# A change to a kernel

A Trainium2 kernel in raw Bass. Each change is traced through the code before it is run; then its result is given, and at the end why.

## The inputs

From the reference program:

~~~python
kernel_name = 'mk_metaformer_d2_conv_nchw256_r2_0f2673'
~~~

The reference program's inputs, by name, type and shape:

~~~text
x: float32 [2, 128, 48, 48]
L0_conv_qkv_w: float32 [384]
L0_conv_qkv_b: float32 [384]
L0_conv_out_w: float32 [128, 128]
L0_conv_pos_table: float32 [225, 8]
L0_ffn_router_w: float32 [8, 128]
L0_ffn_w1: float32 [8, 128, 128]
L0_ffn_b1: float32 [8, 128]
L0_ffn_w2: float32 [8, 128, 128]
L0_ffn_b2: float32 [8, 128]
L1_conv_W1: float32 [1, 1, 9, 1, 1]
L1_conv_W2: float32 [32, 1, 9, 9]
L1_conv_conv1_w: float32 [32, 128]
L1_conv_conv1_b: float32 [32]
L1_conv_conv2_w: float32 [128, 32]
L1_conv_conv2_b: float32 [128]
L1_conv_gn1_g: float32 [32]
L1_conv_gn1_b: float32 [32]
L1_conv_gnm_g: float32 [32]
L1_conv_gnm_b: float32 [32]
L1_conv_gn2_g: float32 [128]
L1_conv_gn2_b: float32 [128]
L1_ffn_gate_w: float32 [128, 16]
L1_ffn_gate_b: float32 [16]
L1_ffn_w1: float32 [16, 128, 256]
L1_ffn_w2: float32 [16, 128, 256]
L1_ffn_w3: float32 [16, 256, 128]
~~~

## The kernel

This version passes the check below. Parts that the changes do not touch are left out, as marked.

~~~python
import concourse.bass as bass
from concourse import mybir
from contextlib import ExitStack
def metaformer_program(nc, x_tok, params, consts, pos_bias, out_wT, conv1_wT, conv2_wT, w2_rows, w1_conv,
                       router_wT, gate_wT, gate_b, moe0_w1, moe0_w2, moe0_b1, moe0_b2, moe1_w12, moe1_w3, pad_rows, out):
    fp32 = mybir.dt.float32
    i32 = mybir.dt.int32
    ALU = mybir.AluOpType
    ACT = mybir.ActivationFunctionType
    AX = mybir.AxisListType.X
    ds = bass.ds
    P = 128
    NB = 2
    IMG = 48
    NT = IMG * IMG
    TT = NT // P
# ... lines 17 to 24 left out
    TG = 3
    NG = TT // TG
    EX = (8, 16)
    RING = 4
    GW = 1
    BITS = 4
    J = -(-((2 * NT + (P - 1) * EX[1]) // P) // RING) * RING
    WORDS = J // RING
    EMAX = max(EX)
# ... lines 34 to 37 left out
    XR = P + 2
# ... lines 39 to 41 left out
    HALF = NT // 4 // 2
    KX, KA = 9, 3
    names = {}
    ctx = ExitStack()
    with ctx:
        def sb(name, shape, dt=fp32):
            return ctx.enter_context(nc.sbuf_tensor(name, shape, dt))
        def S(name):
            if name not in names:
                names[name] = ctx.enter_context(nc.semaphore(name))
            return names[name]
        banks = [ctx.enter_context(nc.psum_tensor(f"bank{i}", [P, 512], fp32)) for i in range(8)]
# ... lines 54 to 57 left out
        XT = [sb(f"residual{b}", [P, TT, P]) for b in range(NB)]
        TNR = [sb(f"normed{b}", [P, TT, XR]) for b in range(NB)]
        TN = [a[:, :, 0:P] for a in TNR]
        QY = [sb(f"qy{b}", [P, NT]) for b in range(NB)]
# ... lines 62 to 75 left out
        CM = [sb(f"chan_major{b}", [P, NT]) for b in range(NB)]
        o = 2 * HALF
        HC = [sb("conv_mid", [P, 2, HALF]), moe0[:, 0:o].rearrange("p (h n) -> p h n", n=HALF)]
        HP = [sb("conv_padded", [P, CB, CX]), moe0[:, o:o + CB * CX].rearrange("p (a x) -> p a x", x=CX)]
# ... lines 80 to 88 left out
        TOEP = sb("toeplitz", [P, KA * KX, P])
        CON = sb("consts", [P, 5 * P + HEADS // 2 + 2 + 32 + 7 * 32 + EMAX + J + TT + RING + TT])
        IDN, TRI, ONE, G2, G8 = (CON[:, k * P:(k + 1) * P] for k in range(5))
# ... lines 92 to 99 left out
        (QW, QB, KW, KB, VW, VB, C1B, N1G, N1B, NMG, NMB, C2B, N2G, N2B) = (PRM[:, k:k + 1] for k in range(14))
# ... lines 101 to 110 left out
        RW = [sb("router_w", [P, EX[0]]), sb("gate_w", [P, EX[1]])]
        GB = sb("gate_b", [P, EX[1]])
# ... lines 113 to 117 left out
        RT = sb("route", [P, 6, EMAX * TT])
        RS = sb("route_small", [P, 8, EMAX])
# ... lines 120 to 122 left out
        EPK = [sb(f"experts_of_tiles{b}", [P, WORDS], i32) for b in range(NB)]
# ... lines 124 to 141 left out
        o = EX[1] * 512
        HB = [big[:, o + k * DG:o + (k + 1) * DG] for k in range(DRING)]
        XG = [big[:, o + h * RING * XR:o + (h + 1) * RING * XR].rearrange("p (r c) -> p r c", c=XR) for h in range(2)]
        XS = [XG[h][:, r, 0:P] for h in range(2) for r in range(RING)]
# ... lines 146 to 151 stand in the diff
            return a[:, :].rearrange("p (r w h q) -> p r w h q", w=HW_, h=2, q=Q)[:, wy, :, hf, :]
        def attend(step, n):
            def at(k):
                b, s = divmod(n - k, STEPS)
                return (n - k, b, s // 2) if 0 <= b < NB else None
            step(n % 2, at)
        block = ctx.enter_context(nc.Block())
        def groups(kind, *where):
            return [(kind, *where, g) for g in range(NG)]
        def every(start, step, pieces):
            return [(start + int(k * step), piece) for k, piece in enumerate(pieces)]
        def taps(b, first, last):
            return [("XT", b, m, min(m + 3, last)) for m in range(first, last, 3)]
        def normed(*ln):
            return [("LN", *ln), ("SQ", *ln), ("LV", *ln), *groups("LT", *ln)]
        def choice(l, b, first, last):
            return [("RC", l, b, k) for k in range(first, last)]
        def routing(l, b):
            return [*normed("LR", l, b), *groups("RT", l, b), ("LG", l, b), ("RC", l, b, 0), ("RE", l, b)]
# ... lines 171 to 178 left out
        def tiles(first, last):
            return [("MT", t) for t in range(first, last)]
        half, shared = DN // 2, NB * STEPS
        KEYS_FIRST, QUERIES_FIRST = [0, 2, 4], [1, 3, 5]
        order = [*groups("ST", 0), ("LN", "LNA", 0), ("SQ", "LNA", 0), ("PRE",), ("LV", "LNA", 0), *groups("LT", "LNA", 0)]
        order += [*groups("LNA", 0), *[("KE", 0, g) for g in KEYS_FIRST + QUERIES_FIRST], *[("QE", 0, g) for g in QUERIES_FIRST + KEYS_FIRST]]
        order += [("EDGE", 0), *groups("ST", 1), ("LN", "LNA", 1), ("SQ", "LNA", 1), ("LV", "LNA", 1)]
        order += beside("A", 0, shared + 8, [
            *every(0, 1, groups("LT", "LNA", 1)), *every(4, 3, groups("LNA", 1)), *every(4, 3, groups("KE", 1)), (20, ("EDGE", 1)),
            *every(12, 4, groups("YA", 0)), *every(13, 4, groups("YS", 0)),
            (34, ("LN", "LR", 0, 0)), (34, ("SQ", "LR", 0, 0)), (35, ("LV", "LR", 0, 0)), *every(36, 1, groups("LT", "LR", 0, 0)),
            *every(37, 1.5, groups("RT", 0, 0)), (46, ("LG", 0, 0)), (47, ("RC", 0, 0, 0)), (47, ("RE", 0, 0)), *every(48, 1, choice(0, 0, 1, 6)),
            (53, ("RX", 0)), *every(36, 4, groups("YA", 1)[:5]), *every(37, 4, groups("YS", 1)[:5])])
        order += [("TO",), ("YA", 1, NG - 1), ("YS", 1, NG - 1), ("LN", "LR", 0, 1)]
# ... lines 193 to 217 stand in the diff
            return [g for g in gns if g[1] == 0].index(ph)
        normed_by = {"LNA": ("LNA",), "XG": ("XL",), "RT": ("LR",)}
        first_a, last_a = order.index(("A", 0)), order.index(("A", shared + 7))
        in_attention = [first_a < order.index(ph) < last_a for ph in group_no]
        t_banks = []
        for n, inside in enumerate(in_attention):
            t_banks.append(n if n < NG else 0 if inside else 1 - t_banks[-1])
        t_turn = [t_banks[NG:n].count(k) for n, k in enumerate(t_banks)]
# ... lines 226 to 234 stand in the diff
            k = on_act(*ph)
            eng.wait_ge(S("ln_done_act" if k else "ln_done_dve"), lt_of[k].index(ph) + 1)
        def ln_wait_all(eng, *ln):
            for k in (False, True):
                mine = [g for g in range(NG) if on_act(*ln, g) == k]
                if mine:
                    ln_wait(eng, *ln, mine[-1])
        def t_bank(n):
            return banks[t_banks[n]]
        def t_wait_full(eng, n):
            eng.wait_ge(S("t_full"), n + 1)
        def t_wait_read(eng, n):
            eng.wait_ge(S(f"t_read{t_banks[n]}"), t_turn[n] + 1)
        def t_wait_bank(eng, n):
            if t_turn[n]:
                eng.wait_ge(S(f"t_read{t_banks[n]}"), t_turn[n])
            if n >= behind_attention:
                eng.wait_ge(S("attn_y"), NB * NW)
        def t_wait_all_read(eng, *ph):
            last = [group_no[(*ph, g)] for g in range(NG)]
            for k in sorted({t_banks[n] for n in last}):
                t_wait_read(eng, max(n for n in last if t_banks[n] == k))
        def t_read(ins, n):
            ins.then_inc(S(f"t_read{t_banks[n]}"), 1)
        def normed_group(pe, *ph):
            kind, *where, b, g = ph
            ln_wait(pe, *normed_by[kind], *where, b, g)
            pe_group(pe, group_no[ph], [TN[b][:, g * TG + k, :] for k in range(TG)])
        def pe_group(pe, n, srcs):
            t_wait_bank(pe, n)
            for k, a in enumerate(srcs):
                ins = nc.tensor.transpose(t_bank(n)[:, k * P:(k + 1) * P], a, IDN)
            ins.then_inc(S("t_full"), 1)
        C1 = ((6, 7), (2, 3))
        TAP = ((6, 7), (4, 5))
# ... lines 270 to 275 stand in the diff
            return banks[{"XC": C1, "XM": TAP, "XU": UP}[name][b][0]][:, DG:DG + 2]
        def through_buffer(h):
            return (J // RING + 1 - h) // 2
        def ring_turn(b, q):
# ... lines 280 to 284 left out
        def run(**phases):
            for name, *where in order:
                if name in phases:
                    phases[name](*where)
        def tile_groups(eng, b, step, lag, experts=True):
            E = EX[1]
# ... lines 291 to 318 left out
        def tile_steps(eng, step):
            E, words, top = EX[1], EPK[0], 2 ** (BITS * RING) - 1
# ... lines 321 to 335 left out
        def _(sp):
# ... lines 337 to 372 left out
            def values(n):
                b, s = divmod(n, STEPS)
                row, hf = divmod(s, 2)
# ... lines 376 to 454 left out
            sp.wait_ge(S("out_stored"), 16 * NB * NG)
        @block.gpsimd
        def _(pool):
# ... lines 458 to 460 left out
            def toeplitz():
                pool.wait_ge(S("consts_in"), 64)
                for b in range(NB):
                    nc.gpsimd.tensor_scalar(TNR[b][:, :, P], HOME, 1.0, None, ALU.mult).then_inc(S("homes_set"), 1)
                    nc.gpsimd.tensor_scalar(NEXT[b][:, :, 0], HOME, float(TG), None, ALU.add).then_inc(S("homes_set"), 1)
                pool.wait_ge(S("small_in"), 16 * 7)
# ... lines 467 to 471 left out
                for j in range(1, 7):
                    nc.gpsimd.tensor_scalar(BND[:, :], DJ[:, 32 * j:32 * j + 32], W1C[:, j + 1:j + 2], None, ALU.mult).then_inc(S("band"), 1)
                    pool.wait_ge(S("band"), 2 * j)
                    nc.gpsimd.tensor_tensor(BAND[:, :], BAND[:, :], BND[:, :], ALU.add).then_inc(S("band"), 1)
                    pool.wait_ge(S("band"), 2 * j + 1)
                for r in range(4):
                    blk = TOEP[32 * r:32 * r + 32, KX + KX // 2, 32 * r:32 * r + 32]
                    nc.gpsimd.tensor_tensor(blk, blk, BAND[32 * r:32 * r + 32, :], ALU.add).then_inc(S("toeplitz"), 1)
                    pool.wait_ge(S("toeplitz"), r + 1)
            def queries(n, b, row):
                if n % STEPS == 0:
                    pool.wait_ge(S("consts_in"), 64)
                    pool.wait_ge(S("q_ready"), NG * (b + 1))
# ... lines 485 to 490 left out
            def shift(n):
# ... lines 492 to 494 left out
                nc.gpsimd.tensor_tensor(sb_, sb_, MXS[:, hf, :].unsqueeze(2).broadcast_to([P, HW_, KEYS]), ALU.subtract).then_inc(S("shifted"), 1)
            def norm(n):
# ... lines 497 to 502 left out
                nc.gpsimd.tensor_tensor(pn, pe_, RRC[:, hf, :].unsqueeze(2).broadcast_to([P, HW_, KEYS]), ALU.mult).then_inc(S("probs"), 1)
            def att(hf, at):
# ... lines 505 to 511 left out
                if at(-2):
                    queries(*at(-2))
            def add_normed(*ph):
                *ln, g = ph
# ... lines 516 to 525 stand in the diff
                nc.gpsimd.tensor_tensor(gv[:, 9:10], gv[:, 5:6], EXPO[:, 0:1], ALU.pow).then_inc(S("gn_root"), 1)
            def dense(n):
                if n < DN:
                    k = n // 4
                    pool.wait_ge(S("gelu"), n + 1)
                    if n % 4 == 0:
                        pool.wait_ge(S(f"gates{k % 3}"), 16 * (k // 3 + 1))
                    nc.gpsimd.tensor_tensor(HB[n % DRING], HB[n % DRING], GB_[k % 3][:, n % 4, :], ALU.mult).then_inc(S("gated"), 1)
            def pad(b):
                if b == 1:
# ... lines 536 to 541 stand in the diff
                pool.wait_ge(S(f"sorted_zero{b}"), 16 * (J // RING))
                half = TT // 2
                def rows(k, t, done):
                    nc.gpsimd.indirect_dma_start(xs_dram[b], bass.IndirectOffsetOnAxis(ap=POS[b][:, k, t:t + 1], axis=0),
# ... lines 546 to 555 left out
            def send_back(b, j):
                if 0 <= j < J:
                    k = ring_turn(b, j // RING)[1]
                    if j % RING == 0:
                        pool.wait_ge(S("tails_read"), b * (J // RING) + j // RING + 1)
# ... lines 561 to 567 stand in the diff
            def scores(n, b, row):
                hf = n % 2
                if n == STEPS:
                    t_wait_all_read(pe, "LNA", b)
# ... lines 572 to 610 left out
            def att(hf, at):
# ... lines 612 to 621 left out
            def attended(b, g):
                pe.wait_ge(S("attn_y"), b * NW + 2 * g + 2)
                pe_group(pe, group_no[("YA", b, g)], [QY[b][:, (g * TG + k) * P:(g * TG + k + 1) * P] for k in range(TG)])
            def logits(l, b):
                E, n = EX[l], group_no[("LG", l, b)]
                if l == 0 and b == 0:
                    pe.wait_ge(S("small_in"), 16 * 7)
                t_wait_all_read(pe, "RT", l, b)
                t_wait_bank(pe, n)
# ... lines 631 to 636 stand in the diff
                t_wait_bank(pe, n)
                c = COMB[:, :, :, :].rearrange("p g e t -> p (g e t)")
                nc.tensor.transpose(t_bank(n)[:, 0:P], c[:, 0:P], IDN)
                nc.tensor.transpose(t_bank(n)[0:NG * ROWS - P, P:2 * P], c[:, P:NG * ROWS], IDN).then_inc(S("t_full"), 1)
            def dense(n):
                def hid(n):
# ... lines 643 to 647 left out
                    if e == 0:
                        t_wait_read(pe, group_no[("RT", 0, b, g)])
# ... lines 650 to 653 left out
                def ym(n):
# ... lines 655 to 658 left out
                    if e == 0:
                        if g == 0:
                            pe.wait_ge(S(f"comb_rows{b}"), 16)
# ... lines 662 to 673 left out
            def route_b(b):
                E = EX[1]
                pe.wait_ge(S("chosen"), b + 1)
                nc.tensor.matmul(banks[PREFIX[b][0]][:, 0:TT * E], TRI, RT[:, 5, 0:TT * E], start=True, stop=True)
                nc.tensor.matmul(banks[PREFIX[b][1]][:, 0:TT * E], ONE, RT[:, 5, 0:TT * E], start=True, stop=True).then_inc(S("prefix"), 1)
            def tile_step(b):
                def tx(j, r, h):
# ... lines 681 to 688 left out
                    nc.tensor.transpose(banks[ROW_BANK[r % 2]][:, 0:P], XS[h * RING + r], IDN).then_inc(S("x_transposed"), 1)
# ... lines 690 to 717 left out
            def first_moe(t):
                if t == 0:
                    pe.wait_ge(S("moe1_in"), 16 * (1 + EX[1] // 2))
# ... lines 721 to 723 left out
            def moe(b):
                pe.wait_ge(S(f"experts{b}"), 1)
                tile_groups(pe, b, tile_step(b), 4)
            def group_stats(name, b):
# ... lines 728 to 730 left out
                pe.wait_ge(S("gn_in"), n + 1)
                nc.tensor.matmul(gn_cols((name, b)), mat, GVB[b][:, 0:2], start=True, stop=True).then_inc(S("gn_sum"), 1)
            def conv1(b):
                t_wait_all_read(pe, "XG", b)
# ... lines 735 to 743 left out
                ins.then_inc(S("conv1"), 1)
            def taps(b, first, last):
                if first == 0:
                    pe.wait_ge(S("hp_ready"), b + 1)
                    if b == 0:
                        pe.wait_ge(S("toeplitz"), 4)
                    else:
                        pe.wait_ge(S("y_read"), NB * NG)
                for m in range(first, last):
                    hh, n = divmod(m, KA * KX)
                    a, kx = divmod(n, KX)
                    ins = nc.tensor.matmul(banks[TAP[b][hh]][:, 0:HALF], TOEP[:, n, :],
                                           HP[b][:, hh * NW // 2 + a:hh * NW // 2 + a + NW // 2, kx:kx + IMG],
                                           start=(n == 0), stop=(n == KA * KX - 1))
                if last == 2 * KA * KX:
# ... lines 759 to 765 stand in the diff
                        pe.wait_ge(S("up_out"), 8 * b)
                if n >= k:
                    pe.wait_ge(S("up_out"), b * 8 + n - k + 1)
                nc.tensor.matmul(banks[UP[b][n % k]][:, 0:HALF], C2W[32 * r:32 * r + 32, :], HC[b][32 * r:32 * r + 32, hh, :],
                                 start=True, stop=True).then_inc(S("up"), 1)
            def conv_sum(b, g):
# ... lines 772 to 783 stand in the diff
                *ln, g = ph
                ln, b = tuple(ln), ln[-1]
                if not on_act(*ph):
                    return
                lv = ln_set(ln)
                act.wait_ge(S("ln_coef"), lns.index(ln) + 1)
# ... lines 790 to 794 left out
            def evac(dst, *ph):
                n, g = group_no[ph], ph[-1]
                t_wait_full(act, n)
                t_read(nc.scalar.activation(dst[:, g * TG * P:(g + 1) * TG * P], t_bank(n)[:, 0:TG * P], ACT.Copy), n)
            def lna(b, g):
# ... lines 800 to 803 left out
                t_wait_full(act, n)
                if g in KEYS_FIRST:
                    act.wait_ge(S("keys0"), KEYS_FIRST.index(g) + 1)
                src = t_bank(n)[:, 0:TG * P]
                nc.scalar.activation(QY[b][:, g * TG * P:(g + 1) * TG * P], src, ACT.Identity, bias=QS[:, 1:2], scale=QS[:, 0:1]).then_inc(S("q_ready"), 1)
# ... lines 809 to 832 left out
            def y_out(b, row):
                act.wait_ge(S("projected"), row + 1 + b * NW)
                nc.scalar.activation(QY[b][:, :].rearrange("p (r w h q) -> p r w h q", w=HW_, h=2, q=Q)[:, row].rearrange("p w h q -> p h w q"),
                                     banks[1][:, 0:NW * Q].rearrange("p (h w q) -> p h w q", h=2, q=Q), ACT.Copy).then_inc(S("attn_y"), 1)
            def att(hf, at):
# ... lines 838 to 845 left out
            def logit_exp(l, b):
                if l == 0:
                    t_wait_read(act, group_no[("LG", l, b)])
                else:
                    act.wait_ge(S("logit_shift"), b + 1)
                nc.scalar.activation(RT[:, 1, 0:TT * EX[l]], RT[:, 0, 0:TT * EX[l]], ACT.Exp).then_inc(S("logit_exp"), 1)
            def dense(n):
                if n < DN:
# ... lines 854 to 857 left out
                    nc.scalar.activation(HB[n % DRING], banks[HBANK[n % 2]][:, 0:DG], ACT.Gelu, bias=B1C[:, e:e + 1]).then_inc(S("gelu"), 1)
            def moe(b):
                def xt(j, r):
# ... lines 861 to 865 left out
                    nc.scalar.activation(XTS[r][:, :], banks[ROW_BANK[r % 2]][:, 0:P], ACT.Copy).then_inc(S("xt_out"), 1)
                def nonlin(j, r):
# ... lines 868 to 870 left out
                    nc.scalar.activation(SG[r % 2][:, :], banks[HID_BANK[r % 2]][:, 0:256], ACT.Silu).then_inc(S("silu"), 1)
                def tail(j, r):
# ... lines 873 to 878 left out
                    nc.scalar.activation(YR[k * RING + r], banks[ROW_BANK[r % 2]][:, 2 * P:3 * P], ACT.Identity, scale=GSLOT[b][:, j:j + 1]).then_inc(S("y_ready"), 1)
# ... lines 880 to 889 left out
            def second_moe(b):
                for j in range(J + 4):
                    moe(b)(j)
            def store(b):
# ... lines 894 to 899 stand in the diff
            def conv1(b):
                act.wait_ge(S("conv1"), b + 1)
                if b == 1:
                    act.wait_ge(S("y_used"), DN)
                for hh in range(2):
                    nc.scalar.activation(HC[b][:, hh, :], banks[C1[b][hh]][:, 0:HALF], ACT.Identity, bias=C1B).then_inc(S("hc_ready"), 1)
            def conv_padded(b):
# ... lines 907 to 912 left out
            def conv_mid(b):
                norm = gn_coef("XM", b)
                for hh in range(2):
                    ins = nc.scalar.activation(HC[b][:, hh, :], banks[TAP[b][hh]][:, 0:HALF], ACT.Relu, **norm)
# ... lines 917 to 923 stand in the diff
                                     ACT.Identity, bias=C2B).then_inc(S("up_out"), 1)
            def conv_out(b, g):
                norm = gn_coef("XU", b)
                cols = slice(g * DG, (g + 1) * DG)
                nc.scalar.activation(QY[b][:, cols], CM[b][:, cols], ACT.Relu, **norm).then_inc(S("z3_ready"), 1)
            def route_a(l, b, g):
                if l == 1:
                    act.wait_ge(S("z3_ready"), (b + 1) * NG)
# ... lines 932 to 938 stand in the diff
            def link(ins):
                chain[0] += 1
                ins.then_inc(S("dve_chain"), 1)
                dve.wait_ge(S("dve_chain"), chain[0])
            tt, ts = nc.vector.tensor_tensor, nc.vector.tensor_scalar
# ... lines 944 to 948 left out
            def layer_norm(*ph):
                b, eps = ph[-1], 1e-5 if ph[0] == "LR" else 1e-6
                n, lv = lns.index(ph), ln_set(ph)
                if n >= 2:
                    ln_wait_all(dve, *lns[n - 2])
# ... lines 954 to 956 left out
                link(tt(lv[:, 2, :], ve, vo, ALU.add))
                ts(lv[:, 0, :], lv[:, 0, :], 0.5, None, ALU.mult)
                link(tt(lv[:, 1, :], lv[:, 1, :], lv[:, 1, :], ALU.mult))
                link(nc.vector.scalar_tensor_tensor(lv[:, 3, :], lv[:, 1, :], float(P // 4), lv[:, 2, :], ALU.mult, ALU.add))
# ... lines 961 to 970 stand in the diff
                *ln, g = ph
                b, lv = ln[-1], ln_set(tuple(ln))
                if on_act(*ph):
# ... lines 974 to 977 left out
            def prepare():
                dve.wait_ge(S("consts_in"), 64)
                ts(QS[:, 0:1], QW, HD ** -0.5, None, ALU.mult)
                ts(QS[:, 1:2], QB, HD ** -0.5, None, ALU.mult).then_inc(S("q_scaled"), 1)
# ... lines 982 to 984 left out
            def first_stats(b, g):
                dve.wait_ge(S(f"x_in{b}{0 if b else g}"), 16)
                tile_stats(b, g)
            def keys(b, g):
                n = group_no[("LNA", b, g)]
                t_wait_full(dve, n)
                if b == 1:
                    ts(QY[b][:, g * TG * P:(g + 1) * TG * P], t_bank(n)[:, 0:TG * P], QS[:, 0:1], QS[:, 1:2], ALU.mult, ALU.add).then_inc(S("q_ready"), 1)
                    dve.wait_ge(S("q_ready"), b * NG + g + 1)
                elif g in QUERIES_FIRST:
                    dve.wait_ge(S("q_ready"), QUERIES_FIRST.index(g) + 1)
# ... lines 996 to 1000 left out
            def edges(k):
                if k == 0:
                    dve.wait_ge(S("keys0"), NG)
                else:
                    t_wait_all_read(dve, "LNA", k)
# ... lines 1006 to 1008 left out
                nc.vector.tensor_copy(rows[:, NW], rows[:, NW - 1, WS - 1:WS].broadcast_to([P, WS, GRID, WS])).then_inc(S("edge"), 1)
            def three(ap):
                return ap.rearrange("p (w k) -> p w k", k=KEYS)
            def top(n):
# ... lines 1013 to 1016 left out
                tt(three(SB_[hf]), three(banks[2 + hf][:, 0:W]), BIAS[:, :].unsqueeze(1).broadcast_to([P, HW_, KEYS]), ALU.add).then_inc(S("biased"), 1)
                dve.wait_ge(S("biased"), n + 1)
                nc.vector.tensor_reduce(MXS[:, hf, :], three(SB_[hf]), AX, ALU.max).then_inc(S("maxed"), 1)
            def sums(n):
                hf = n % 2
                dve.wait_ge(S("exps"), n + 1)
                nc.vector.tensor_reduce(RSM[:, hf, :], three(PE_[hf]), AX, ALU.add).then_inc(S("summed"), 1)
# ... lines 1024 to 1026 left out
                nc.vector.reciprocal(RRC[:, hf, :], RSM[:, hf, :]).then_inc(S("rsum"), 1)
            def att(hf, at):
# ... lines 1029 to 1032 left out
            def add_group(m, b, g):
                t_wait_full(dve, m)
                xt = XT[b][:, g * TG:(g + 1) * TG, :]
                t_read(tt(xt, xt, t_bank(m)[:, 0:TG * P].rearrange("p (t c) -> p t c", c=P), ALU.add), m)
            def attended(b, g):
                add_group(group_no[("YA", b, g)], b, g)
            def attended_stats(b, g):
                t_wait_read(dve, group_no[("YA", b, g)])
                tile_stats(b, g)
            def route_views(l):
                E = EX[l]
                return (lambda k: RT[:, k, 0:TT * E].rearrange("p (t e) -> p t e", e=E), [RV[:, k, :] for k in range(4)],
                        lambda v: v.unsqueeze(2).broadcast_to([P, TT, E]), lambda v: v.unsqueeze(1).broadcast_to([P, TT, E]))
            def choose(l, b, piece):
                E, n = EX[l], l * NB + b
# ... lines 1048 to 1064 stand in the diff
                    link(nc.vector.reciprocal(v[1], v[0]))
                    link(tt(row(1), row(1), over_e(v[1]), ALU.mult))
                if piece in (2, 3):
                    k = piece - 2
# ... lines 1069 to 1075 left out
                if piece == 4:
                    if l:
                        tt(row(5), row(2), row(3), ALU.add).then_inc(S("chosen"), 1)
# ... lines 1079 to 1087 left out
                        tt(TNR[b][:, :, P + 1], v[0], v[3], ALU.mult)
                        tt(NEXT[b][:, :, 1], v[1], v[3], ALU.mult).then_inc(S("first_gates"), 1)
                if piece == 5 and l == 0:
                    tt(row(0), row(2), over_e(GATE[b][:, 0, :]), ALU.mult)
# ... lines 1092 to 1097 stand in the diff
                if b:
                    dve.wait_ge(S("comb_stored0"), 32)
                n = NG * ROWS - P
                link(nc.vector.tensor_copy(CMS[:, 0:P], t_bank(m)[:, 0:P]))
                t_read(nc.vector.tensor_copy(CMS[0:n, P:2 * P], t_bank(m)[0:n, P:2 * P]), m)
            def dense(n):
                if n >= DLAG and (n - DLAG) % EX[0] == EX[0] - 1:
                    added((n - DLAG) // EX[0])
            def added(gg):
                b, g = divmod(gg, NG)
                dve.wait_ge(S(f"normed_added{b}"), g + 1)
                dve.wait_ge(S("y_used"), EX[0] * (gg + 1))
                xt = XT[b][:, g * TG:(g + 1) * TG, :]
                tt(xt, xt, banks[YBANK[gg % 2]][:, 0:DG].rearrange("p (t c) -> p t c", c=P), ALU.add).then_inc(S("y_read"), 1)
# ... lines 1112 to 1117 left out
            def slots(b):
                l, E = 1, EX[1]
                c = TT * E
                row, v, over_e, over_t = route_views(l)
# ... lines 1122 to 1124 left out
                nc.vector.memset(RT[:, 1, 0:c], 1.0).then_inc(S("dve_chain"), 1)
# ... lines 1126 to 1148 left out
            def tile_experts(b):
                E, en = EX[1], RS[:, 3, 0:EX[1]]
# ... lines 1151 to 1160 left out
            def tile_step(b):
# ... lines 1162 to 1166 left out
                def first(j, r):
# ... lines 1168 to 1170 left out
                    tt(HID[r][:, :], SG[r % 2][:, :], banks[HID_BANK[r % 2]][:, 256:512], ALU.mult).then_inc(S("hid1"), 1)
                def tails(j, h):
                    dve.wait_ge(S(f"xs_in{h}"), (j - RING * h) * (16 // (2 * RING)) + 16 * (1 + b * through_buffer(h)))
                    nc.vector.tensor_copy(HOMES[b][:, ds(j, RING)], XG[h][:, :, P])
                    nc.vector.tensor_copy(GSLOT[b][:, ds(j, RING)], XG[h][:, :, P + 1]).then_inc(S("tails_read"), 1)
# ... lines 1176 to 1187 left out
            def first_moe(t):
                if t == 0:
                    dve.wait_ge(S("moe1_in"), 16 * (1 + EX[1] // 2))
                    dve.wait_ge(S("experts0"), 1)
                first_tiles(t)
            def moe(b):
                dve.wait_ge(S(f"experts{b}"), 1)
                tile_groups(dve, b, tile_step(b), 4)
            def combine(b):
                for g in range(NG):
                    xt = XT[b][:, g * TG:(g + 1) * TG, :].rearrange("p t c -> p (t c)")
# ... lines 1199 to 1246 stand in the diff
                add_group(group_no[("XZ", b, g)], b, g)
                t_wait_read(dve, group_no[("XZ", b, g)])
# ... lines 1249 to 1255 stand in the diff
    P, E, J, TT = 128, 16, 52, 18
    p = np.arange(P)
    j = np.arange(7)[:, None, None] + 1
    d = ((p[None, :, None] % 32) - np.arange(32)[None, None, :] + 4 == j)
# ... lines 1260 to 1267 left out
def kernel(**inputs):
# ... lines 1269 to 1273 left out
    P = 128
# ... lines 1275 to 1281 left out
    index = ((qi - 4 * ky - ty + 7) * 15 + (qj - 4 * kx - tx + 7)).reshape(16, 64)
# ... lines 1283 to 1315 left out
~~~

## The check

Each version is built for the chip and then run in the instruction-level simulator with its race detector on. The run must end, and the outputs must be finite and agree with the reference within bounds. A version can fail by a data race, a semaphore race, a deadlock, NaN or inf, wrong values, a read of memory that it has not written, or a refusal by the build. The simulator fills memory that was never written with NaN and refuses most reads of bytes that still belong to an earlier tile.

## Change 1, to the kernel above

~~~diff
--- before.py
+++ after.py
@@ -146,6 +146,9 @@
         YL = [[a[:, k * 6 * P:(k + 1) * 6 * P] for a in pair for k in range(NG // 2)]
               for pair in (QY, [t[:, :, :].rearrange("p t c -> p (t c)") for t in TNR])]
         EXPO = sb("minus_half", [P, 1])
+        GWC = sb("gate_w_centred", [P, EX[1]])
+        ONE_STD = sb("one_plus_std", [P, TT])
+        LGP = [sb(f"logits_of_norm{b}", [P, TT * EX[1]]) for b in range(NB)]
         GST = sb("gn_stats", [P, 6, 6])
         GVB = [sb(f"gn_values{b}", [P, 12]) for b in range(NB)]
         def of_step(a, wy, hf):
@@ -193,25 +196,25 @@
         order += beside("D", 0, half + DLAG, [
             (3, ("SQ", "LR", 0, 1)), (3, ("LV", "LR", 0, 1)), *every(5, 2, groups("LT", "LR", 0, 1)), *every(7, 2, groups("RT", 0, 1)),
             *every(2, 4, groups("AN", "LR", 0, 0)), (19, ("LG", 0, 1)), (20, ("RC", 0, 1, 0)), (21, ("RE", 0, 1)), *every(22, 1, choice(0, 1, 1, 6)),
-            (33, ("RX", 1)), *every(28, 4, groups("AN", "LR", 0, 1))])
+            (33, ("RX", 1)), (40, ("GC", 0)), *every(28, 4, groups("AN", "LR", 0, 1))])
         order += [("LN", "XL", 0)]
         order += beside("D", half + DLAG, DN + DLAG, [
-            (52, ("PW", "XL", 0)), (52, ("LV", "XL", 0)), *every(53, .5, groups("LT", "XL", 0)), *every(54, .5, groups("XG", 0)),
-            *every(57, 2, groups("AN", "XL", 0)), (58, ("XC", 0)), (59, ("XCE", 0)), (59, ("GN", "XC", 0)), (61, ("GS", "XC", 0)), (62, ("PG", "XC", 0)),
-            (64, ("XCH", 0)), *every(65, 1 / 6, taps(0, 0, 54)), (68, ("GN", "XM", 0)), (70, ("GS", "XM", 0)), (71, ("PG", "XM", 0)), (73, ("XMH", 0)),
-            *every(74, 1 / 3, [("XU", 0, n) for n in range(8)]), (77, ("GN", "XU", 0)), (80, ("GS", "XU", 0)), (81, ("PG", "XU", 0)),
-            *every(83, .5, groups("XUH", 0)), *every(84, .5, groups("XZ", 0)), (89, ("LN", "LR", 1, 0)), (90, ("PW", "LR", 1, 0)),
-            (90, ("LV", "LR", 1, 0)), *every(92, .5, groups("LT", "LR", 1, 0)), *every(93, .5, groups("RT", 1, 0)), (96, ("LG", 1, 0)),
-            (97, ("RC", 1, 0, 0)), (97, ("RE", 1, 0)), (98, ("RC", 1, 0, 1))])
-        order += [*normed("XL", 1), *groups("XG", 1), ("RC", 1, 0, 2), ("XC", 1), ("XCE", 1), ("RC", 1, 0, 3), ("RC", 1, 0, 4), ("RP", 0),
-                  ("GN", "XC", 1), ("GS", "XC", 1), ("XCH", 1), *groups("AN", "XL", 1), ("RS", 0), *taps(1, 0, 54), ("RJ", 0),
-                  ("GN", "XM", 1), ("GS", "XM", 1), ("XMH", 1), *[("XU", 1, n) for n in range(8)],
-                  ("GN", "XU", 1), ("GS", "XU", 1)]
-        MID_TILES = 13
-        order += [*groups("XUH", 1), *groups("XZ", 1), *normed("LR", 1, 1), *groups("RT", 1, 1), ("LG", 1, 1), ("RC", 1, 1, 0), ("RE", 1, 1), *choice(1, 1, 1, 2),
-                  *tiles(0, 3), ("RC", 1, 1, 2), *tiles(3, 6), ("RC", 1, 1, 3), *tiles(6, 10), ("RC", 1, 1, 4), *tiles(10, 13)]
-        order += [("RP", 1), ("RS", 1), ("RJ", 1), *tiles(MID_TILES, J + 4), ("M", 1), *[("F", b) for b in range(NB)]]
-        group_no = {ph: k for k, ph in enumerate(ph for ph in order if ph[0] in ("LNA", "YA", "RT", "LG", "RX", "XG", "XZ"))}
+            (52, ("LV", "XL", 0)), *every(52, .5, groups("LT", "XL", 0)), *every(53, .5, groups("XG", 0)),
+            *every(56, 2, groups("AN", "XL", 0)), (57, ("XC", 0)), (58, ("XCE", 0)), (58, ("GN", "XC", 0)), (59, ("LB", 0, 0)), (60, ("GS", "XC", 0)),
+            (61, ("LB", 0, 1)), (61, ("PG", "XC", 0)), (63, ("XCH", 0)), *every(64, 1 / 6, taps(0, 0, 54)), (66, ("GN", "XM", 0)), (68, ("GS", "XM", 0)),
+            (69, ("PG", "XM", 0)), (71, ("XMH", 0)), *every(72, 1 / 3, [("XU", 0, n) for n in range(8)]), (74, ("GN", "XU", 0)), (77, ("GS", "XU", 0)),
+            (78, ("PG", "XU", 0)), *every(79, .5, groups("XUH", 0)), *every(80, .25, [(kind, 0, g) for g in range(NG) for kind in ("XZ", "LZ")]),
+            (85, ("LN", "LR", 1, 0)), (85, ("LV", "LR", 1, 0)), (86, ("RC", 1, 0, 0)), (88, ("RE", 1, 0)), (89, ("RC", 1, 0, 1)), (90, ("RC", 1, 0, 2)),
+            (92, ("RC", 1, 0, 3)), *every(91, 2, groups("LT", "LR", 1, 0)[:2]), (94, ("RC", 1, 0, 4)), (95, ("RP", 0)), (96, ("PD", 1)), (96, ("RS", 0)),
+            *every(96, .5, groups("LT", "LR", 1, 0)[2:])])
+        order += [*normed("XL", 1), *groups("XG", 1), ("XC", 1), ("XCE", 1), ("GN", "XC", 1), ("LB", 1, 0), ("GS", "XC", 1), ("GQ", "XC", 1), ("XCH", 1),
+                  ("LB", 1, 1), *groups("AN", "XL", 1), ("RJ", 0), *taps(1, 0, 54),
+                  ("GN", "XM", 1), ("KW", 8, "hc_ready", 2 * NB), ("GS", "XM", 1), ("KW", 12, "hc_ready", 2 * NB), ("XMH", 1), *[("XU", 1, n) for n in range(8)],
+                  ("GN", "XU", 1), ("GS", "XU", 1), *tiles(0, 4), *groups("XUH", 1), *[(kind, 1, g) for g in range(NG) for kind in ("XZ", "LZ")],
+                  ("LN", "LR", 1, 1), *tiles(4, 6), ("LV", "LR", 1, 1), ("RC", 1, 1, 0), ("RE", 1, 1), *groups("LT", "LR", 1, 1), *tiles(6, 7), ("RC", 1, 1, 1),
+                  *tiles(7, 9), ("RC", 1, 1, 2), *tiles(9, 11), ("RC", 1, 1, 3), *tiles(11, 13), ("RC", 1, 1, 4), ("RP", 1), *tiles(13, 14), ("RS", 1), ("RJ", 1),
+                  *tiles(14, J + 4), ("M", 1), *[("F", b) for b in range(NB)]]
+        group_no = {ph: k for k, ph in enumerate(ph for ph in order if ph[0] in ("LNA", "YA", "RT", "LG", "RX", "XG", "XZ", "GC") or ph[0] == "LB" and ph[2] == 0)}
         lns = [ph[1:] for ph in order if ph[0] == "LN"]
         gns = [ph[1:] for ph in order if ph[0] == "GN"]
         def n_of_root(ph):
@@ -226,9 +229,9 @@
         behind_attention = max(n for n, inside in enumerate(in_attention) if inside) + 1
         def on_act(*ph):
             *ln, g = ph
-            return ln[0] in ("LNA", "LR", "XL") and not (g % 2 == 0 and tuple(ln) in (("LNA", 0), ("LNA", 1), ("XL", 0), ("XL", 1), ("LR", 1, 0), ("LR", 1, 1)))
+            return ln[0] in ("LNA", "LR", "XL") and not (g % 2 == 0 and tuple(ln) in (("LNA", 0), ("LNA", 1), ("XL", 0), ("XL", 1)))
         lt_of = {k: [ph[1:] for ph in order if ph[0] == "LT" and on_act(*ph[1:]) == k] for k in (False, True)}
-        ROOT_BY_POOL = (("XL", 0), ("LR", 1, 0))
+        NEWTON = (("XL", 0), ("LR", 1, 0), ("LR", 1, 1))
         def ln_set(ln):
             return LNV[lns.index(ln) % 2]
         def ln_wait(eng, *ph):
@@ -270,6 +273,7 @@
         UP = ((6, 7), (4, 5))
         HBANK, YBANK = (2, 3), (4, 5)
         PREFIX = ((6, 7), (4, 5))
+        LOGIT_BANK = (7, 5)
         HID_BANK, ROW_BANK = (6, 7), (2, 3)
         def gn_cols(ph):
             name, b = ph
@@ -516,10 +520,6 @@
                 b, tiles = ln[-1], slice(g * TG, (g + 1) * TG)
                 ln_wait(pool, *ph)
                 nc.gpsimd.tensor_tensor(XT[b][:, tiles, :], XT[b][:, tiles, :], TN[b][:, tiles, :], ALU.add).then_inc(S(f"normed_added{b}"), 1)
-            def ln_root(*ph):
-                lv = ln_set(ph)
-                pool.wait_ge(S("ln_var"), lns.index(ph) + 1)
-                nc.gpsimd.tensor_tensor(lv[:, 5, :], lv[:, 3, :], EXPO[:, 0:1].broadcast_to([P, TT]), ALU.pow).then_inc(S("ln_root"), 1)
             def gn_root(name, b):
                 gv = GVB[b]
                 pool.wait_ge(S("gn_var"), n_of_root((name, b)) + 1)
@@ -536,6 +536,7 @@
                     pool.wait_ge(S("y_used"), DN)
                     nc.gpsimd.memset(HP[1][:, :, :], 0.0).then_inc(S("pad_zero"), 1)
             def scatter(b):
+                ln_wait_all(pool, "LR", 1, b)
                 pool.wait_ge(S(f"routed{b}"), 1)
                 pool.wait_ge(S("first_gates"), b + 1)
                 pool.wait_ge(S("homes_set"), 2 * NB)
@@ -561,7 +562,7 @@
                     pool.wait_ge(S("y_ready"), b * J + j + 1)
                     nc.gpsimd.indirect_dma_start(yt_dram[b], bass.IndirectOffsetOnAxis(ap=HOMES[b][:, j:j + 1], axis=0),
                                                  YR[k * RING + j % RING], None).then_inc(S(f"y_sent{k}"), 16)
-            run(A=lambda n: attend(att, n), TO=toeplitz, AN=add_normed, D=dense, XC=pad, RS=scatter, PW=ln_root, PG=gn_root,
+            run(A=lambda n: attend(att, n), TO=toeplitz, AN=add_normed, D=dense, PD=pad, RS=scatter, PG=gn_root,
                 MT=lambda t: send_back(0, t - 4), M=lambda b: [send_back(b, j) for j in range(J)])
         @block.tensor
         def _(pe):
@@ -631,6 +632,32 @@
                 for t in range(TT):
                     ins = nc.tensor.matmul(t_bank(n)[:, t * E:(t + 1) * E], CM[b][:, t * P:(t + 1) * P], RW[l][:, :], start=True, stop=True)
                 ins.then_inc(S("t_full"), 1)
+            def keep_clock(n, bank_free, count):
+                pe.wait_ge(S(bank_free), count)
+                for k in range(n):
+                    nc.tensor.matmul(banks[3][:, 0:P], IDN, IDN, start=True, stop=True)
+            def gate_sums(k):
+                n = group_no[("GC", k)]
+                pe.wait_ge(S("small_in"), 16 * 7)
+                t_wait_bank(pe, n)
+                nc.tensor.matmul(t_bank(n)[:, 0:EX[1]], ONE, RW[1][:, :], start=True, stop=True).then_inc(S("t_full"), 1)
+            def norm_logits(b, h):
+                E, n = EX[1], group_no[("LB", b, 0)]
+                if h == 0:
+                    t_wait_read(pe, group_no[("GC", 0)])
+                    t_wait_all_read(pe, "XG", b)
+                    t_wait_bank(pe, n)
+                for t in range(h * TT // 2, (h + 1) * TT // 2):
+                    ins = nc.tensor.matmul(t_bank(n)[:, t * E:(t + 1) * E], QY[b][:, t * P:(t + 1) * P], GWC[:, :], start=True, stop=True)
+                if h:
+                    ins.then_inc(S("t_full"), 1)
+            def conv_logits(b, g):
+                E = EX[1]
+                pe.wait_ge(S("z3_ready"), b * NG + g + 1)
+                for t in range(g * TG, (g + 1) * TG):
+                    ins = nc.tensor.matmul(banks[LOGIT_BANK[b]][:, t * E:(t + 1) * E], QY[b][:, t * P:(t + 1) * P], GWC[:, :], start=True, stop=True)
+                if g == NG - 1:
+                    ins.then_inc(S("conv_logits"), 1)
             def comb_rows(b):
                 n = group_no[("RX", b)]
                 pe.wait_ge(S("comb_set"), b + 1)
@@ -759,7 +786,7 @@
                     ins.then_inc(S("conv2"), 1)
             def conv2(b, n):
                 k = len(UP[b])
-                r, hh = divmod(n, 2)
+                hh, r = divmod(n, 4)
                 if n == 0:
                     pe.wait_ge(S("z_ready"), b + 1)
                     if b:
@@ -772,12 +799,12 @@
                 pe.wait_ge(S("z3_ready"), b * NG + g + 1)
                 pe_group(pe, group_no[("XZ", b, g)], [QY[b][:, (g * TG + k) * P:(g * TG + k + 1) * P] for k in range(TG)])
             run(LNA=lambda *w: normed_group(pe, "LNA", *w), A=lambda n: attend(att, n), YA=attended, RT=lambda *w: normed_group(pe, "RT", *w), LG=logits, RX=comb_rows,
-                D=dense, RP=route_b, M=moe, MT=first_moe, XG=lambda *w: normed_group(pe, "XG", *w), XC=conv1, XT=taps, GS=group_stats, XU=conv2, XZ=conv_sum)
+                D=dense, RP=route_b, M=moe, MT=first_moe, XG=lambda *w: normed_group(pe, "XG", *w), XC=conv1, XT=taps, KW=keep_clock, GC=gate_sums, LB=norm_logits, LZ=conv_logits, GS=group_stats, XU=conv2, XZ=conv_sum)
         @block.scalar
         def _(act):
             def sqrt_of(*ph):
                 act.wait_ge(S("ln_var"), lns.index(ph) + 1)
-                assert ph not in ROOT_BY_POOL
+                assert ph not in NEWTON
                 lv = ln_set(ph)
                 nc.scalar.activation(lv[:, 4, :], lv[:, 3, :], ACT.Sqrt).then_inc(S("ln_std"), 1)
             def normalize(*ph):
@@ -894,6 +921,11 @@
                 for g in range(NG):
                     act.wait_ge(S("out_ready"), b * NG + g + 1)
                     nc.scalar.dma_start(out[b, :, g * TG:(g + 1) * TG, :], XT[b][:, g * TG:(g + 1) * TG, :]).then_inc(S("out_stored"), 16)
+            def gn_sqrt(name, b):
+                gv = GVB[b]
+                assert (name, b) == ("XC", 1)
+                act.wait_ge(S("gn_var1"), 1)
+                nc.scalar.activation(gv[:, 6:7], gv[:, 5:6], ACT.Sqrt).then_inc(S("gn_std"), 1)
             def gn_coef(name, b):
                 act.wait_ge(S("gn_coef"), gns.index((name, b)) + 1)
                 return {"bias": GVB[b][:, 8:9], "scale": GVB[b][:, 7:8]}
@@ -917,7 +949,7 @@
                 ins.then_inc(S("z_ready"), 1)
             def conv2(b, n):
                 cm = CM[b][:, :].rearrange("p (n y x) -> p n y x", y=WS, x=WS)
-                r, hh = divmod(n, 2)
+                hh, r = divmod(n, 4)
                 act.wait_ge(S("up"), b * 8 + n + 1)
                 nc.scalar.activation(cm[:, hh * NW * NW // 2:(hh + 1) * NW * NW // 2, r, :],
                                      banks[UP[b][n % len(UP[b])]][:, 0:HALF].rearrange("p (n x) -> p n x", x=WS),
@@ -932,7 +964,7 @@
                 evac(CM[b], "RT", l, b, g)
             nc.scalar.preload_act_table(ACT.Sqrt)
             run(SQ=sqrt_of, LT=normalize, QE=lna, A=lambda n: attend(att, n), RT=route_a, RE=logit_exp, D=dense, M=second_moe, MT=moe(0),
-                XG=lambda b, g: evac(QY[b], "XG", b, g), XCE=conv1, XCH=conv_padded, XMH=conv_mid, XU=conv2, XUH=conv_out, F=store)
+                XG=lambda b, g: evac(QY[b], "XG", b, g), XCE=conv1, GQ=gn_sqrt, XCH=conv_padded, XMH=conv_mid, XU=conv2, XUH=conv_out, F=store)
         @block.vector
         def _(dve):
             chain = [0]
@@ -961,10 +993,13 @@
                 ts(lv[:, 3, :], lv[:, 3, :], 1.0 / P, eps, ALU.mult, ALU.add).then_inc(S("ln_var"), 1)
             def coefficients(*ph):
                 lv = ln_set(ph)
-                if ph in ROOT_BY_POOL:
-                    dve.wait_ge(S("ln_root"), ROOT_BY_POOL.index(ph) + 1)
+                if ph in NEWTON:
+                    chain_done = lns.index(ph) + 1
+                    dve.wait_ge(S("ln_var"), chain_done)
+                    newton(lv[:, 3, :], lv[:, 5, :], lv[:, 4, :])
+                    link(ts(lv[:, 5, :], lv[:, 5, :], NEWTON_SCALE, None, ALU.mult))
                 else:
-                    dve.wait_ge(S("ln_std"), [ln for ln in lns if ln not in ROOT_BY_POOL].index(ph) + 1)
+                    dve.wait_ge(S("ln_std"), [ln for ln in lns if ln not in NEWTON].index(ph) + 1)
                     link(nc.vector.reciprocal(lv[:, 5, :], lv[:, 4, :]))
                 nc.vector.scalar_tensor_tensor(lv[:, 6, :], lv[:, 0, :], -1.0, lv[:, 5, :], ALU.mult, ALU.mult).then_inc(S("ln_coef"), 1)
             def normalize(*ph):
@@ -1048,17 +1083,19 @@
                 c = TT * E
                 row, v, over_e, over_t = route_views(l)
                 if piece == 0:
+                    if l == 1:
+                        dve.wait_ge(S("conv_logits"), b + 1)
+                        link(tt(RT[:, 0, 0:c], LGP[b][:, :], banks[LOGIT_BANK[b]][:, 0:c], ALU.add))
+                        link(tt(row(0), row(0), over_e(ln_set(("LR", 1, b))[:, 5, :]), ALU.mult))
+                        link(tt(row(0), row(0), over_t(GB[:, :]), ALU.add))
+                        link(nc.vector.tensor_reduce(v[0], row(0), AX, ALU.max))
+                        tt(row(0), row(0), over_e(v[0]), ALU.subtract).then_inc(S("logit_shift"), 1)
+                        return
                     m = group_no[("LG", l, b)]
                     t_wait_full(dve, m)
                     lg = t_bank(m)[:, 0:c].rearrange("p (t e) -> p t e", e=E)
-                    if l == 0:
-                        link(nc.vector.tensor_reduce(v[0], lg, AX, ALU.max))
-                        t_read(tt(row(0), lg, over_e(v[0]), ALU.subtract), m)
-                    else:
-                        t_read(tt(row(0), lg, over_t(GB[:, :]), ALU.add), m)
-                        t_wait_read(dve, m)
-                        link(nc.vector.tensor_reduce(v[0], row(0), AX, ALU.max))
-                        tt(row(0), row(0), over_e(v[0]), ALU.subtract).then_inc(S("logit_shift"), 1)
+                    link(nc.vector.tensor_reduce(v[0], lg, AX, ALU.max))
+                    t_read(tt(row(0), lg, over_e(v[0]), ALU.subtract), m)
                 if piece == 1:
                     dve.wait_ge(S("logit_exp"), n + 1)
                     link(nc.vector.tensor_reduce(v[0], row(1), AX, ALU.add))
@@ -1092,6 +1129,20 @@
                     link(tt(row(1), row(3), over_e(GATE[b][:, 1, :]), ALU.mult))
                     parts = [RT[:, k, 0:c].rearrange("p (g t e) -> p g t e", e=E, t=TG) for k in range(2)]
                     tt(COMB[:, :, :, :].rearrange("p g e t -> p g t e"), parts[0], parts[1], ALU.add).then_inc(S("comb_set"), 1)
+            def centre_gate(k):
+                m = group_no[("GC", k)]
+                t_wait_full(dve, m)
+                t_read(nc.vector.scalar_tensor_tensor(GWC[:, :], t_bank(m)[:, 0:EX[1]], -1.0 / P, RW[1][:, :], ALU.mult, ALU.add), m)
+            def norm_logits(b, h):
+                if h == 0:
+                    return
+                E, m = EX[1], group_no[("LB", b, 0)]
+                lv = ln_set(("XL", b))
+                link(tt(ONE_STD[:, :], lv[:, 3, :], lv[:, 5, :], ALU.mult))
+                link(ts(ONE_STD[:, :], ONE_STD[:, :], 1.0, None, ALU.add))
+                t_wait_full(dve, m)
+                t_read(tt(LGP[b][:, :].rearrange("p (t e) -> p t e", e=E), t_bank(m)[:, 0:TT * E].rearrange("p (t e) -> p t e", e=E),
+                          ONE_STD[:, :].unsqueeze(2).broadcast_to([P, TT, E]), ALU.mult), m)
             def comb_rows(b):
                 m = group_no[("RX", b)]
                 t_wait_full(dve, m)
@@ -1199,48 +1250,57 @@
                     dve.wait_ge(S(f"y_back{b}{g}"), 16)
                     link(tt(xt, xt, YL[b][g][:, 0:DG], ALU.add))
                     tt(xt, xt, YL[b][g][:, DG:2 * DG], ALU.add).then_inc(S("out_ready"), 1)
-            def newton(gv):
-                v, y, t = gv[:, 5:6], gv[:, 9:10], gv[:, 6:7]
-                link(ts(v, v, 1e-5, None, ALU.add))
+            NEWTON_SCALE = -1.0 / 8192
+            def newton(v, y, t):
                 link(ts(y.bitcast(i32), v.bitcast(i32), 1, None, ALU.logical_shift_right))
                 link(ts(y.bitcast(i32), y.bitcast(i32), -1.0, float(0x5f3759df), ALU.mult, ALU.add))
-                for _ in range(4):
-                    link(nc.vector.scalar_tensor_tensor(t, y, y, v, ALU.mult, ALU.mult))
-                    link(ts(t, t, -0.5, 1.5, ALU.mult, ALU.add))
-                    link(tt(y, y, t, ALU.mult))
+                for three in (3.0, 12.0, 768.0):
+                    if v.shape[-1] == 1:
+                        link(nc.vector.scalar_tensor_tensor(t, y, y, v, ALU.mult, ALU.mult))
+                    else:
+                        link(tt(t, y, y, ALU.mult))
+                        link(tt(t, t, v, ALU.mult))
+                    link(nc.vector.scalar_tensor_tensor(y, t, three, y, ALU.subtract, ALU.mult))
             def gn(ph, chunks, gamma, beta):
                 gv, n = GVB[ph[1]], gns.index(ph)
-                for k, a in enumerate(chunks):
+                for k, (a, ready) in enumerate(chunks):
+                    if ready:
+                        dve.wait_ge(S("up_out"), ready)
                     ins = nc.vector.bn_stats(GST[:, k, :], a)
                 link(ins)
                 link(nc.vector.bn_aggr(gv[:, 2:4], GST[:, 0:len(chunks), :]))
                 ts(gv[:, 0:1], gv[:, 2:3], 1.0, None, ALU.mult)
-                link(tt(gv[:, 4:5], gv[:, 2:3], gv[:, 2:3], ALU.mult))
-                tt(gv[:, 1:2], gv[:, 4:5], gv[:, 3:4], ALU.add).then_inc(S("gn_in"), 1)
+                nc.vector.scalar_tensor_tensor(gv[:, 1:2], gv[:, 2:3], gv[:, 2:3], gv[:, 3:4], ALU.mult, ALU.add).then_inc(S("gn_in"), 1)
                 dve.wait_ge(S("gn_sum"), n + 1)
                 nc.vector.tensor_copy(gv[:, 2:4], gn_cols(ph)).then_inc(S("gn_read"), 1)
                 dve.wait_ge(S("gn_read"), n + 1)
                 link(tt(gv[:, 4:5], gv[:, 2:3], gv[:, 2:3], ALU.mult))
-                link(tt(gv[:, 5:6], gv[:, 3:4], gv[:, 4:5], ALU.subtract))
+                ins = nc.vector.scalar_tensor_tensor(gv[:, 5:6], gv[:, 3:4], 1e-5, gv[:, 4:5], ALU.add, ALU.subtract)
                 if ph[1] == 0:
-                    ts(gv[:, 5:6], gv[:, 5:6], 1e-5, None, ALU.add).then_inc(S("gn_var"), 1)
+                    ins.then_inc(S("gn_var"), 1)
                     dve.wait_ge(S("gn_root"), n_of_root(ph) + 1)
+                    link(tt(gv[:, 7:8], gv[:, 9:10], gamma, ALU.mult))
+                elif ph[0] == "XC":
+                    ins.then_inc(S("gn_var1"), 1)
+                    dve.wait_ge(S("gn_std"), 1)
+                    link(nc.vector.reciprocal(gv[:, 9:10], gv[:, 6:7]))
+                    link(tt(gv[:, 7:8], gv[:, 9:10], gamma, ALU.mult))
                 else:
-                    newton(gv)
-                link(tt(gv[:, 7:8], gv[:, 9:10], gamma, ALU.mult))
+                    link(ins)
+                    newton(gv[:, 5:6], gv[:, 9:10], gv[:, 6:7])
+                    link(nc.vector.scalar_tensor_tensor(gv[:, 7:8], gv[:, 9:10], NEWTON_SCALE, gamma, ALU.mult, ALU.mult))
                 link(tt(gv[:, 10:11], gv[:, 2:3], gv[:, 7:8], ALU.mult))
                 tt(gv[:, 8:9], beta, gv[:, 10:11], ALU.subtract).then_inc(S("gn_coef"), 1)
             def conv1(b):
                 dve.wait_ge(S("hc_ready"), 2 * (b + 1))
-                gn(("XC", b), [HC[b][:, hh, :] for hh in range(2)], N1G, N1B)
+                gn(("XC", b), [(HC[b][:, hh, :], 0) for hh in range(2)], N1G, N1B)
             def conv_mid(b):
                 dve.wait_ge(S("conv2"), b + 1)
                 dve.wait_ge(S("hp_ready"), b + 1)
-                gn(("XM", b), [banks[TAP[b][hh]][:, 0:HALF] for hh in range(2)], NMG, NMB)
+                gn(("XM", b), [(banks[TAP[b][hh]][:, 0:HALF], 0) for hh in range(2)], NMG, NMB)
             def conv2(b):
                 dve.wait_ge(S("z_ready"), b + 1)
-                dve.wait_ge(S("up_out"), 8 * (b + 1))
-                gn(("XU", b), [CM[b][:, k * NT // 6:(k + 1) * NT // 6] for k in range(6)], N2G, N2B)
+                gn(("XU", b), [(CM[b][:, k * NT // 6:(k + 1) * NT // 6], 8 * b + (4 if k < 3 else 8)) for k in range(6)], N2G, N2B)
             def conv_sum(b, g):
                 if g == 0:
                     dve.wait_ge(S(f"normed_added{b}"), 2 * NG)
@@ -1249,7 +1309,7 @@
                 tile_stats(b, g)
             def group_norm(name, b):
                 {"XC": conv1, "XM": conv_mid, "XU": conv2}[name](b)
-            run(PRE=prepare, ST=first_stats, LN=layer_norm, LV=coefficients, LT=normalize, KE=keys, EDGE=edges, A=lambda n: attend(att, n), YA=attended, YS=attended_stats, RC=choose, RX=comb_rows, D=dense, RS=slots, RJ=tile_experts, M=moe, MT=first_moe,
+            run(PRE=prepare, ST=first_stats, LN=layer_norm, LV=coefficients, LT=normalize, KE=keys, EDGE=edges, A=lambda n: attend(att, n), YA=attended, YS=attended_stats, RC=choose, RX=comb_rows, GC=centre_gate, LB=norm_logits, D=dense, RS=slots, RJ=tile_experts, M=moe, MT=first_moe,
                 GN=group_norm, XZ=conv_sum, F=combine)
 def constants():
     import numpy as np
~~~

### Trace

1. Hunks in order.
 - SBUF gains GWC [128,16], ONE_STD [128,18] and two LGP [128,288].
 - `order` is rewritten: GC, LB, LZ, GQ, KW and PD enter; PW, RT/LG for l=1 and `MID_TILES` leave. `group_no` counts GC and ("LB", b, 0).
 - `on_act` puts every LR 1 group on ACT. `NEWTON` replaces `ROOT_BY_POOL`.
 - LOGIT_BANK = (7, 5).
 - Pool loses `ln_root`; `scatter` gains an LN wait; `pad` runs as PD.
 - PE gains `keep_clock` (bank 3), `gate_sums`, `norm_logits`, `conv_logits`. conv2 uses `hh, r = divmod(n, 4)` on PE and ACT.
 - ACT gains `gn_sqrt`.
 - DVE: `coefficients`, `choose` piece 0, `centre_gate`, `norm_logits`, `newton`, `gn` with per-chunk waits.

2. Is the new logit the same number? GC forms ONEᵀ·RW[1], the channel sum, and `-1.0 / P` times it plus RW[1] gives a gate whose columns sum to zero. The residual is x = mean + std·n, then n is added by AN and z3 by XZ. The centred gate kills the mean, leaving (1+std)·gate·n + gate·z3. ONE_STD is lv3·lv5 + 1; lv3 is var+eps and lv5 its inverse root, so the product is std. RC multiplies by the LR 1 lv5 and adds GB. The algebra holds.

3. Newton by hand. With t = y²v, the first trip gives y(t−3) = −2·y1. Second: t = 4·y1²v, so −2·y1·(t−12) = 16·y2. Third: t = 256·y2²v, so 16·y2·(t−768) = −8192·y3. NEWTON_SCALE is −1/8192, sign and size right. A 3.4% starting error falls to about 2e-3, 5e-6, then rounding. For [P,1] the second y is a pointer scalar; for [P,18] two linked `tt` are used. Every step is linked.

4. Is lv still alive when LB and RC read it? `lns` is LNA0, LNA1, LR00, LR01, XL0, LR10, XL1, LR11, indices 0..7. XL0 is set 0 and the next user is XL1; ("LB", 0, 1) sits at 61, earlier on DVE. LR10 is set 1, read by RC at 86 before LN LR11. LB 1 1 reads XL1 from set 0, while LR11 takes set 1. `ln_std` counts exclude NEWTON entries, and SQ phases exist for exactly the others, XL 1 included through `normed`. Counts agree.

5. Transpose-bank groups. LB takes one number at h=0 and increments `t_full` at h=1. Could another group increment between? For b=0, 59 to 61 holds only GS and AN; for b=1, GS, GQ and XCH. None counts. GC at 40 follows RX 1 at 33, and its DVE reader issues `t_read`. LB waits `t_wait_read(pe, group_no[("GC", 0)])`, so GWC is written, and `t_wait_all_read(pe, "XG", b)`, so QY holds n. RW[1] is behind `small_in` 112; its load line is omitted.

6. QY is later overwritten with z3 by `conv_out`. ACT waits `gn_coef` of XU, behind a PE GS matmul issued after LB. The Trainium skill says MATMULs complete in program order, so the LB reads are finished. YL[0] also lies in both QYs, but its rows need tile outputs that PE makes after LZ 1.

7. Bank 7 for LZ 0: UP[0] = (6, 7). `z3_ready` comes from ACT after `conv_out`, after all ACT evacuations of bank 7; the XU statistics lie in bank 6. DVE reads bank 7 after `conv_logits` ≥ 1, incremented by the last matmul of g=5. RP 0 then writes 6 and 7 only after `chosen`, which follows that read. For b=1, bank 5 has the same shape: UP[1] evacuated, LZ, RC 1 1 0, then PREFIX[1]. Tiles use 2, 3, 6, 7, so tiles(0,4) between GS XU 1 and XUH do not touch 4 or 5. Each matmul is its own start/stop group on disjoint columns, 288 fp32 in all, inside a bank.

8. `keep_clock` writes bank 3, and C1[1] = (2, 3). It waits `hc_ready` ≥ 4, two increments per b, so ACT has read bank 3. The XC sums are in bank 2. The first tile's transpose follows on PE, and its reader waits `x_transposed`, a later PE completion.

9. conv2 reorder: n = 0..3 is hh=0, 4..7 hh=1. ACT writes CM columns hh·72·16 onwards, 1152 per half. The DVE chunks are 384 wide, so k<3 covers 0..1151 and needs `8 * b + 4`; k≥3 waits for 8b+8. ACT completes in order, so the counts mean those halves. PE's `n % k` bank wait is unaffected.

10. GN edits: gv0 is written by an unlinked `ts`, followed by an `scalar_tensor_tensor` that increments `gn_in`. DVE is strict FIFO per the Trainium skill, so the later completion covers gv0 for PE; the second instruction does not read gv0. XC 1 uses `gn_var1`, then ACT Sqrt, then `gn_std` ≥ 1, each once. On ACT, GQ precedes XCH, which needs the result: no cycle. XM 1 and XU 1 link `ins` before newton. Variance plus 1e-5 minus mean² matches the old value.

11. With RT 1 gone, who orders LT LR 1 against the scatter of TNR? `ln_wait_all(pool, "LR", 1, b)` does: all six groups are on ACT, so it waits for g=5. The old XL values in TN[0] are read by Pool's AN; DVE's `conv_sum` waits `normed_added` 2·NG before LN, hence before ACT's LT.

12. Deadlock at 96. Pool stands in PD for `y_used` DN = 96 (two images, six groups, eight experts). Its D(95) is already issued, so PE's remaining D steps need nothing more from Pool. Then RS 0 waits `routed0`: DVE slots at 96 needs `prefix`, PE RP at 95 needs `chosen`, DVE RC 4 at 94; that goes back to RE at 88, RC 0 at 86, LZ by 82.75. ACT's LT groups end at 97.5 without needing Pool. AN XL 1 follows on Pool, and DVE XZ 1 comes later. The `beside` and slots bodies are omitted, but the printed waits point backwards. HP[1] is cleared after moe0 was last read.

13. MT before XUH 1: ACT, DVE and PE each run tiles(0,4) at the same place; Pool's send_back begins at t=4. RJ 0 stands before them in DVE order, so `experts0` can arrive. The SP loop is omitted.

14. Operands: every new DVE instruction has at most one PSUM input, and Pool gets no PSUM operand. Growth is about 2.4 KiB per partition; the total cannot be formed here.

15. No fault was found. The riskiest new access is LZ into bank 7, shared with UP[0], PREFIX[0] and the tiles; it is closed by `pe.wait_ge(S("z3_ready"), b * NG + g + 1)` before and `conv_logits` with `chosen` after. The remaining doubt lies in omitted SP code and the SBUF total. The forecast is that the version passes.

Verdict before the run: it passes the check (chance of passing: 79 in 100).

### Result

The version passed the check. It also gave the right result on a Trainium2 chip.

## Why change 1 passed

A near version deadlocked:

~~~text
DeadlockException: Deadlock detected!
simulate(): machine quiescent with 44 timeline(s) still parked — deadlock:
  core 0 I-10681: parked on SemWait { wait: SyncWait { sync_type: semaphore, id: 204, ant_name: Some("gn_sum"), wait_mode: sem_ge_imm, wait_value: Some(6), wait_reg: None }, receive_overhead_ns: 7 }
  core 0 I-1328: parked on SemWait { wait: SyncWait { sync_type: semaphore, id: 145, ant_name: Some("tails_read"), wait_mode: sem_ge_imm, wait_value: Some(1), wait_reg: None }, receive_overhead_ns: 8 }
[cut]
~~~

From that version to this one:

~~~diff
--- before.py
+++ after.py
@@ -211,5 +211,5 @@
                   ("LB", 1, 1), *groups("AN", "XL", 1), ("RJ", 0), *taps(1, 0, 54),
                   ("GN", "XM", 1), ("KW", 8, "hc_ready", 2 * NB), ("GS", "XM", 1), ("KW", 12, "hc_ready", 2 * NB), ("XMH", 1), *[("XU", 1, n) for n in range(8)],
-                  ("GN", "XU", 1), *tiles(0, 4), ("GS", "XU", 1), *groups("XUH", 1), *[(kind, 1, g) for g in range(NG) for kind in ("XZ", "LZ")],
+                  ("GN", "XU", 1), ("GS", "XU", 1), *tiles(0, 4), *groups("XUH", 1), *[(kind, 1, g) for g in range(NG) for kind in ("XZ", "LZ")],
                   ("LN", "LR", 1, 1), *tiles(4, 6), ("LV", "LR", 1, 1), ("RC", 1, 1, 0), ("RE", 1, 1), *groups("LT", "LR", 1, 1), *tiles(6, 7), ("RC", 1, 1, 1),
                   *tiles(7, 9), ("RC", 1, 1, 2), *tiles(9, 11), ("RC", 1, 1, 3), *tiles(11, 13), ("RC", 1, 1, 4), ("RP", 1), *tiles(13, 14), ("RS", 1), ("RJ", 1),
~~~

The pass turns on one place in `order`. DVE runs `("GN", "XU", 1)` and halts inside `gn` at `dve.wait_ge(S("gn_sum"), n + 1)`. `gns` is XC 0, XM 0, XU 0, XC 1, XM 1, XU 1, so n = 5 and the value is 6. Only PE's `group_stats` raises it. The passing order puts `("GS", "XU", 1)` directly after that GN and before `*tiles(0, 4)`, so PE reaches the matmul without tile work from DVE.

The near version put the four tiles between the two. Its message shows I-10681 parked on `gn_sum` 6, which fits DVE in that GN. DVE's tile steps come later in its own program, so `tails_read` stays 0. The wait for `tails_read` 1 (I-1328) is likely Pool's `send_back(0, 0)`. DVE had raised `gn_in` before it halted, and moving GS alone cures the fault, so PE was stuck in the tiles with GS behind it. What it waited for there, perhaps a DVE product such as `hid1`, cannot be read: PE's tile waits are left out and its entry is cut.

The rule comes from the code: Pool, PE, ACT and DVE each take their phases in `order`, so a phase that answers another engine's halt must not stand behind work needing what comes later in that halted engine's own program. The moved line is the whole difference between the two versions.

The trace in hindsight. The forecast was right, but the deciding place is hardly argued. Step 13 says the engines "each run tiles(0,4) at the same place"; it never asks whether GS XU 1 stands ahead of those tiles on PE while DVE waits for `gn_sum`. Step 7 mentions the tiles between GS and XUH only for banks.

Step 5 is false in "59 to 61 holds only GS and AN": that stretch lies in `beside("D", ...)`, so D steps run there too. D is not in `group_no`, so its conclusion stands. Step 12 misplaces two times: `every` adds `int(k * step)`, so the last LZ 0 is at 82, not 82.75, and the last LT of LR 1 0 is at 97, not 97.5; the order it argues from is unchanged. Step 10 calls `gv[:, 3:4]` the variance, but there it holds the group's mean square, which is why mean² is subtracted; the match with the old value stands.

Steps 5, 12 and 13 lean on left-out bodies: the `small_in` load, `beside`, slots and the SP loop. The pass settles the SBUF total and the SP doubt for the simulator run; the chip result was also right.

To carry over. When a reordering slips pipelined tile work between a phase where one engine halts for a sum and the phase on another engine that makes it, check that the maker comes before any work needing what comes later in the halted engine's own program.
